# A change to a kernel

A Trainium2 kernel in raw Bass. Each change is traced through the code before it is run; then its result is given, and at the end why.

## The inputs

From the reference program:

~~~python
kernel_name = 'mk_adaln_ffn_d2_seqx_r4_22bd80'
~~~

The reference program's inputs, by name, type and shape:

~~~text
x: float32 [32, 64, 1024]
itok_B_0_15: int32 [32]
itok_B_3_7: int32 [32]
L0_cond_weights: float32 [16, 64, 64]
L0_ffn_lora_A: float32 [8, 16, 1024]
L0_ffn_lora_B: float32 [8, 1024, 16]
L0_ffn_W: float32 [1024, 1024]
L0_ffn_bias: float32 [1024]
L0_ffn_lora_weights: float32 [8]
L1_cond_A: float32 [8, 1024, 16]
L1_cond_B: float32 [8, 16, 1024]
L1_ffn_gate_codes: int32 [2752, 1024]
L1_ffn_gate_scales: float32 [2752, 16]
L1_ffn_up_codes: int32 [2752, 1024]
L1_ffn_up_scales: float32 [2752, 16]
L1_ffn_down_codes: int32 [1024, 2752]
L1_ffn_down_scales: float32 [1024, 43]
~~~

## The kernel

This version passes the check below. Parts that the changes do not touch are left out, as marked.

~~~python
from contextlib import ExitStack
import numpy as np
import concourse.bass as bass
from concourse import mybir
F32 = mybir.dt.float32
F32R = mybir.dt.float32r
I32 = mybir.dt.int32
ALU = mybir.AluOpType
ACT = mybir.ActivationFunctionType
ds = bass.ds
NF4 = [-1.0, -0.6961928009986877, -0.5250730514526367, -0.39491748809814453, -0.28444138169288635,
       -0.18477343022833234, -0.09105003625154495, 0.0, 0.07958029955625534, 0.16093020141124725,
       0.24611230194568634, 0.33791524171829224, 0.44070982933044434, 0.5626170039176941,
       0.7229568362236023, 1.0]
MID = 8
UPPER = [(0.08134990185499191, 0.07958029955625534), (0.0918029248714447, 0.06250645220279694),
         (0.12190713733434677, -0.046918708831071854), (0.2770431339740753, -0.9393019676208496)]
LOWER = [(0.09105003625154495, 0.09105003625154495), (0.09966794401407242, 0.11423040181398392),
         (0.1301555186510086, 0.2558600902557373), (0.30380719900131226, 1.430457592010498)]
LINES = [UPPER[0], UPPER[1], LOWER[0], LOWER[1], UPPER[2], LOWER[2], UPPER[3], LOWER[3]]
NLINES = len(LINES)
COMBOS = 7
def check_lines():
    for code, level in enumerate(NF4):
        at = [np.float32(np.float64(code - MID) * m + c) for m, c in UPPER + LOWER]
        up, low = max(0.0, *at[:4]), min(0.0, *at[4:])
        assert np.float32(up + low) == np.float32(level)
def adaln_ffn(nc, x, cond_id, adapter_id, cond_w, lora_a, lora_b, w0, bias0, lora_w, ad_a, ad_b,
              gate_codes, gate_scales, up_codes, up_scales, down_codes, down_scales, out):
    check_lines()
    SAMPLES, CH, D = x.shape
    P = 128
    ROWS = SAMPLES * CH
    NT = ROWS // P
    PER = P // CH
    DC = D // P
    HALF = 512
    NCOND = cond_w.shape[0]
    NAD, RANK, _ = ad_b.shape
    NR = NAD * RANK
    LORA_SCALE = 32 / lora_a.shape[1]
    HID = gate_codes.shape[0]
    BLK = D // gate_scales.shape[1]
    SB = gate_scales.shape[1]
    DSB = down_scales.shape[1]
    CHUNKS = HID // P
    REM = HID - CHUNKS * P
    G = 3
    GROUPS = CHUNKS // G
    NB = ROWS // HALF
    TPB = HALF // P
    ITER_A = 7
    UPI = 2 * CHUNKS // ITER_A
    TAIL_U = 2 * CHUNKS
    REST_U = TAIL_U + 1
    DOWN_U = REST_U + 1
    UNITS = DOWN_U + CHUNKS
    assert NR == P and 2 * REM == P and GROUPS * G == CHUNKS and ITER_A * UPI == TAIL_U
    assert UPI == 6 and NT == 2 * ITER_A + 2 and GROUPS % 2 == 1 and BLK == 64 and RANK == 16
    RING = 4
    x_rows = x.rearrange("s c d -> (s c) d")
    out_rows = out.rearrange("s c d -> (s c) d")
    x1_dram = nc.dram_tensor("x1_scratch", [ROWS, D], F32, kind="Internal").ap()
    ga_hi_dram = nc.dram_tensor("ga_hi_scratch", [CHUNKS + 1, P, 2 * P], F32, kind="Internal").ap()
    ga_lo_dram = nc.dram_tensor("ga_lo_scratch", [CHUNKS + 1, P, 2 * P], F32, kind="Internal").ap()
    with ExitStack() as ctx:
        def sb(name, shape, dt, where=ctx):
            return where.enter_context(nc.sbuf_tensor(name, shape, dt))
        def sem(name):
            return ctx.enter_context(nc.semaphore(name))
        ident = sb("ident", [P, P], F32)
        mid = sb("mid", [P, 1], I32)
        one = sb("one", [P, 1], F32)
        line_c = sb("line_c", [P, NLINES], F32)
        gu_scales = sb("gu_scales", [P, CHUNKS + 1, 2, SB], F32)
        d_scales = sb("d_scales", [P, DC, DSB], F32)
        mask = sb("mask", [P, SAMPLES], F32)
        bx_hi = sb("bx_hi", [P, ROWS], F32R)
        bx_lo = sb("bx_lo", [P, ROWS], F32R)
        codes = sb("codes", [P, 2, D], I32)
        ring = sb("ring", [P, RING, D], F32)
        lower = sb("lower", [P, D], F32)
        val = sb("val", [P, 2, D], F32)
        phase_a = ExitStack()
        we_hi = sb("we_hi", [P, DC, D], F32R, phase_a)
        we_lo = sb("we_lo", [P, DC, D], F32R, phase_a)
        xs = sb("xs", [P, 2, D], F32, phase_a)
        x1s = sb("x1s", [P, D], F32, phase_a)
        x1t = sb("x1t", [P, DC, P], F32, phase_a)
        y_hi = sb("y_hi", [P, DC, P], F32R, phase_a)
        y_lo = sb("y_lo", [P, DC, P], F32R, phase_a)
# ... lines 92 to 109 left out
        part_f = sb("part_f", [P, 1], F32, phase_a)
        ad_araw = ring[:, 1, :].rearrange("p (n q r) -> p n q r", n=NAD, q=DC)
        lbq = ring[:, 0, :].rearrange("p (q n r) -> p q n r", n=NAD, q=DC)
        w_chunk = [x1s[:, :].rearrange("p (q j) -> p q j", q=DC), x1t[:, :, :]]
        phase_a.close()
        acc = sb("acc", [P, NT, D], F32)
        wd_hi = sb("wd_hi", [P, 2, G, D], F32R)
        wd_lo = sb("wd_lo", [P, 2, G, D], F32R)
        in_hi = sb("in_hi", [P, 2, G, HALF], F32R)
        in_lo = sb("in_lo", [P, 2, G, HALF], F32R)
        st_hi = sb("st_hi", [P, G, 2, P], F32R)
        st_lo = sb("st_lo", [P, G, 2, P], F32R)
        silu_g = sb("silu_g", [P, 2, HALF], F32)
        inter = sb("inter", [P, 2, HALF], F32)
        ps_y = ctx.enter_context(nc.psum_tensor("ps_y", [P, D], F32))
        ps_z = ctx.enter_context(nc.psum_tensor("ps_z", [P, D], F32))
        ps_t = ctx.enter_context(nc.psum_tensor("ps_t", [P, D], F32))
        ps_g = ctx.enter_context(nc.psum_tensor("ps_g", [P, HALF], F32))
        ps_u = ctx.enter_context(nc.psum_tensor("ps_u", [P, HALF], F32))
        ps_o = [ps_y, ps_z]
        ids_in = sem("ids_in")
        ad_ids_in = sem("ad_ids_in")
# ... lines 132 to 153 left out
        lb_scaled = sem("lb_scaled")
        setup_t = sem("setup_t")
        setup_evac = sem("setup_evac")
        we_mm = sem("we_mm")
        we_hi_ready = sem("we_hi_ready")
        we_lo_ready = sem("we_lo_ready")
        shifted = sem("shifted")
        lines = sem("lines")
        combo = sem("combo")
        scaled = sem("scaled")
        t_done = sem("t_done")
        wt_ready = sem("wt_ready")
        ga_mm = sem("ga_mm")
        ga_evac = sem("ga_evac")
        ga_step = sem("ga_step")
        ga_split = sem("ga_split")
        y_mm = sem("y_mm")
        y_hi_ready = sem("y_hi_ready")
        y_lo_ready = sem("y_lo_ready")
# ... lines 173 to 184 left out
        silu_ready = sem("silu_ready")
        inter_ready = sem("inter_ready")
        in_hi_ready = sem("in_hi_ready")
        in_lo_ready = sem("in_lo_ready")
        down_mm = sem("down_mm")
        added = sem("added")
        REST = -1
        def loads_of(pair, par, behind_tail=False):
            return 16 * (pair + 1 + (behind_tail and par == 0))
        def chunk_no(g, b, k):
            return b if is_rest(g) else NB * (1 + G * g) + G * b + k
        def is_rest(g):
            return isinstance(g, int) and g == REST
        def next_chunk(g, b, k, last):
            if k < 0 or k >= G or (b == NB - 1 and last):
                return None
            if b == NB - 1:
                return (0 if is_rest(g) else g + 1), 0, k
            return (g, b + 1, k) if k == 0 or not is_rest(g) else None
        def chunk_slot(g, b, k):
            return b % 2 if is_rest(g) else (G * b + k) % 2
        def next_units(g):
            return DOWN_U if is_rest(g) else DOWN_U + G * (g + 1)
        def wait(eng, semaphore, count):
            if not isinstance(count, int) or count > 0:
                eng.wait_ge(semaphore, count)
        block = ctx.enter_context(nc.Block())
        @block.sync
        def _(sp):
            def load_x(tile, slot):
                if not isinstance(tile, int) or tile > 1:
                    sp.wait_ge(y_mm, tile - 1)
                    sp.wait_ge(xb_ready, tile - 1)
                sp.dma_start(xs[:, slot, :], x_rows[ds(tile * P, P), :]).then_inc(x_in[slot], 16)
            def load_gu(n, par, chunk):
                wait(sp, lines, NLINES * (n - 1))
                sp.dma_start(codes[:, par, :], (up_codes if par else gate_codes)[ds(chunk * P, P), :]
                             ).then_inc(codes_in[par], 16)
            def load_down(n, par, col, width):
                sp.wait_ge(lines, NLINES * (n - 1))
                sp.dma_start(codes[:, par, :].rearrange("p (t i) -> p t i", t=DC)[:, :, 0:width],
                             down_codes.rearrange("(t p) i -> p t i", p=P)[:, :, ds(col, width)]
                             ).then_inc(codes_in[par], 16)
            def store_x1(tile):
                sp.wait_ge(x1_ready, tile + 1)
                sp.dma_start(x1_dram[ds(tile * P, P), :], x1s[:, :]).then_inc(x1_out, 16)
            def store_ga(chunk):
                sp.wait_ge(ga_split, chunk + 1)
                for src, dst in ((ga_hi, ga_hi_dram), (ga_lo, ga_lo_dram)):
                    sp.dma_start(dst[ds(chunk, 1), :, :].rearrange("a p n -> p a n"),
                                 src[:, :].bitcast(F32).rearrange("p (a n) -> p a n", a=1)
                                 ).then_inc(ga_out, 16)
            load_gu(0, 0, 0)
            sp.dma_start(cond_ids[:, :], cond_id.rearrange("(a s) -> a s", a=1)).then_inc(ids_in, 16)
            load_x(0, 0)
            load_x(1, 1)
            load_gu(1, 1, 0)
            sp.wait_ge(ids_in, 16)
            sp.wait_ge(bd_zeroed, 1)
            with sp.Fori(0, NT) as m:
                for half in range(PER):
                    cid = sp.value_load(cond_ids[0:1, ds(PER * m + half, 1)], min_val=0, max_val=NCOND - 1)
                    sp.dma_start(cond_bd[half * CH:(half + 1) * CH, ds(m, 1), half * CH:(half + 1) * CH],
                                 cond_w[ds(cid, 1), :, :].rearrange("a c e -> c a e")).then_inc(bd_in, 16)
            def iteration(i, first=False, last=False):
                for s in range(UPI):
                    n = UPI * i + s + 2
                    if not last or s < UPI - 2:
                        load_gu(n, s % 2, G * i + s // 2 + 1)
                    elif s == UPI - 2:
                        sp.wait_ge(lines, NLINES * (n - 1))
                        for half, src in enumerate((gate_codes, up_codes)):
                            sp.dma_start(codes[half * REM:(half + 1) * REM, 0, :], src[CHUNKS * P:HID, :]
                                         ).then_inc(codes_in[0], 16)
                    else:
                        load_down(n, 1, CHUNKS * P, REM)
                    if s == 1 and not first:
                        store_ga(G * i - 1)
                    if s % 3 == 2:
                        load_x(2 * i + 2 + s // 3, s // 3)
                        store_x1(2 * i + s // 3)
                    if s == 3:
                        store_ga(G * i)
                    if s == 5:
                        store_ga(G * i + 1)
            iteration(0, first=True)
            with sp.Fori(1, ITER_A - 1) as i:
                iteration(i)
            iteration(ITER_A - 1, last=True)
# ... lines 274 to 278 left out
            store_x1(NT - 1)
            sp.wait_ge(z_mm, NT)
            sp.wait_ge(x1_out, 16 * NT)
            for b in range(NB):
                sp.dma_start(acc[:, b * TPB:(b + 1) * TPB, :],
                             x1_dram[b * HALF:(b + 1) * HALF, :].rearrange("(t p) d -> p t d", p=P)
                             ).then_inc(acc_in[b], 16)
            with sp.Fori(1, CHUNKS // 2) as j:
                for par in range(2):
                    load_down(DOWN_U + 2 * j + par, par, (2 * j + par) * P, P)
            load_down(DOWN_U + CHUNKS - 1, 0, (CHUNKS - 1) * P, P)
            for t in range(NT):
                sp.wait_ge(added, NT * GROUPS + t + 1)
                sp.dma_start(out_rows[t * P:(t + 1) * P, :], acc[:, t, :]).then_inc(out_done, 16)
            sp.wait_ge(out_done, 16 * NT)
        @block.gpsimd
        def _(pool):
            pool.memset(ident[:, :], 0.0).then_inc(ident_ready, 1)
            pool.wait_ge(ident_ready, 1)
            pool.affine_select(out=ident[:, :], in_=ident[:, :], compare_op=ALU.not_equal, fill=1.0, base=0,
                               pattern=[[-1, P]], channel_multiplier=1).then_inc(ident_ready, 1)
            pool.iota(part_i[:, :], pattern=[[0, 1]], base=0, channel_multiplier=1).then_inc(part_ready, 1)
            def shift(pair, par, behind_tail=False):
                pool.wait_ge(codes_in[par], loads_of(pair, par, behind_tail))
                pool.tensor_tensor(codes[:, par, :], codes[:, par, :], mid[:, :].to_broadcast([P, D]), ALU.subtract
                                   ).then_inc(shifted, 1)
            def scale(n, par, scales, part=None):
                pool.wait_ge(combo, COMBOS * (n + 1))
                v = val[:, par, :].rearrange("p (b j) -> p b j", j=BLK) if part is None else part
                pool.tensor_tensor(v, v, scales, ALU.mult).then_inc(scaled, 1)
            def gu_scale(chunk, kind):
                return gu_scales[:, ds(chunk, 1), kind, :].rearrange("p a b -> p (a b)").unsqueeze(2
                                 ).to_broadcast([P, SB, BLK])
            def add_bias(tile, slot, i):
                pool.wait_ge(x_in[slot], 16 * (i + 1))
                wait(pool, x1_out, 16 * tile)
                wait(pool, x1t_mm, tile)
                pool.tensor_tensor(x1s[:, :], xs[:, slot, :], bias_b[:, :], ALU.add).then_inc(xb_ready, 1)
            def split_ga(chunk):
                pool.wait_ge(ga_evac, chunk + 1)
                wait(pool, ga_out, 32 * chunk)
                pool.tensor_tensor(ga_hi[:, :], ga_f[:, :], one[:, :].to_broadcast([P, 2 * P]), ALU.mult
                                   ).then_inc(ga_step, 1)
                pool.wait_ge(ga_step, chunk + 1)
                pool.tensor_tensor(ga_lo[:, :], ga_f[:, :], ga_hi[:, :].bitcast(F32), ALU.subtract
                                   ).then_inc(ga_split, 1)
            def split_bx(tile):
                hi, lo = bx_hi[:, ds(tile * P, P)], bx_lo[:, ds(tile * P, P)]
                pool.wait_ge(bx_masked, tile + 1)
                pool.tensor_tensor(hi, bx_f[:, :], one[:, :].to_broadcast([P, P]), ALU.mult
                                   ).then_inc(bx_step, 1)
                pool.wait_ge(bx_step, tile + 1)
                pool.tensor_tensor(lo, bx_f[:, :], hi.bitcast(F32), ALU.subtract).then_inc(bx_split, 1)
            def iteration(i, first=False, last=False):
                for s in range(UPI):
                    n, par = UPI * i + s, s % 2
                    shift(UPI // 2 * i + s // 2 + 1, par, last and s >= UPI - 2)
                    if s % 3 == 0:
                        add_bias(2 * i + s // 3, s // 3, i)
                    if s == 1 and not first:
                        split_bx(2 * i - 1)
                        split_ga(G * i - 1)
                    if s == 3:
                        split_ga(G * i)
                    if s == 4:
                        split_bx(2 * i)
                    if s == 5:
                        split_ga(G * i + 1)
                    scale(n, par, gu_scale(G * i + s // 2, par))
            pool.memset(mid[:, :], MID).then_inc(consts_ready, 1)
            pool.memset(one[:, :], 1.0).then_inc(consts_ready, 1)
            pool.wait_ge(consts_ready, 2)
            shift(0, 0)
            shift(0, 1)
            pool.wait_ge(bias_in, 16)
            pool.wait_ge(scales_in, 16 * 5)
            pool.wait_ge(we_mm, DC)
            iteration(0, first=True)
            with pool.Fori(1, ITER_A - 1) as i:
                iteration(i)
            iteration(ITER_A - 1, last=True)
            def scale_down(c, n, par):
                v = val[:, par, :].rearrange("p (t b j) -> p t b j", t=DC, j=BLK)
                scale(n, par, d_scales[:, :, ds(2 * c, 2)].unsqueeze(3).to_broadcast([P, DC, 2, BLK]), v)
# ... lines 363 to 384 left out
        def _(act):
# ... lines 386 to 390 left out
            def load_w(jc):
                if jc >= 2:
                    act.wait_ge(we_mm, jc - 1)
                act.dma_start(w_chunk[jc % 2], w_qj[:, :, jc * P:(jc + 1) * P]).then_inc(w_in[jc % 2], 16)
# ... lines 395 to 402 left out
                act.dma_start(gu_scales[:, 0:CHUNKS, kind, :],
                              src[0:CHUNKS * P, :].rearrange("(c p) b -> p c b", p=P)).then_inc(scales_in, 16)
                act.dma_start(gu_scales[kind * REM:(kind + 1) * REM, CHUNKS, 0, :], src[CHUNKS * P:HID, :]
                              ).then_inc(scales_in, 16)
            act.dma_start(d_scales[:, :, :], down_scales.rearrange("(t p) b -> p t b", p=P)
                          ).then_inc(scales_in, 16)
            def line(n, k, par):
                if k == 0:
                    act.wait_ge(shifted, n + 1)
                if k < RING:
                    wait(act, combo, COMBOS * n - 4 + k)
                elif k % 2 == 0:
                    act.wait_ge(combo, COMBOS * n + k // 2 - 1)
                slope, _ = LINES[k]
                act.activation(ring[:, k % RING, :], codes[:, par, :], ACT.Relu if k == 0 else ACT.Identity,
                               bias=line_c[:, k:k + 1], scale=slope).then_inc(lines, 1)
            def first_lines(n, par):
                for k in range(RING):
                    line(n, k, par)
            def last_lines(n, par):
                for k in range(RING, NLINES):
                    line(n, k, par)
            def evac_t(n, par):
                act.wait_ge(t_done, n + 1)
                wait(act, ga_mm, n - 1)
                act.activation(wt[:, par, :, :], ps_t[:, :].rearrange("p (q i) -> p q i", q=DC), ACT.Copy
                               ).then_inc(wt_ready, 1)
            def evac_y(tile):
                act.wait_ge(y_mm, tile + 1)
                wait(act, z_mm, tile)
                act.activation(y_hi[:, :, :].rearrange("p q t -> p (q t)"), ps_y[:, :], ACT.Copy
                               ).then_inc(y_hi_ready, 1)
            def evac_x1t(tile):
                act.wait_ge(x1t_mm, tile + 1)
                wait(act, bx_mm, tile)
                act.activation(x1t[:, :, :].rearrange("p q t -> p (q t)"), ps_y[:, :], ACT.Copy
                               ).then_inc(x1t_ready, 1)
            def evac_ga(chunk):
                act.wait_ge(ga_mm, 2 * chunk + 2)
                wait(act, ga_split, chunk)
                act.activation(ga_f[:, :], ps_g[:, 0:2 * P], ACT.Copy).then_inc(ga_evac, 1)
            act.wait_ge(setup_t, 1)
            act.activation(lbt[:, :], ps_t[:, :], ACT.Copy).then_inc(setup_evac, 1)
            act.wait_ge(setup_t, 2)
            act.activation(ad_bt[:, :, :].rearrange("p q t -> p (q t)"), ps_y[:, :], ACT.Copy
                           ).then_inc(setup_evac, 1)
            act.wait_ge(line_c_ready, NLINES)
            act.wait_ge(ad_at_ready, 1)
            for jc in range(DC):
# ... lines 452 to 460 left out
            def iteration(i, first=False):
                for s in range(UPI):
                    n, par, tile = UPI * i + s, s % 2, 2 * i + s // 3
                    if s % 3 == 0:
                        evac_y(tile)
                    line(n + 1, 0, 1 - par)
                    line(n + 1, 1, 1 - par)
                    if s % 3 == 2:
                        evac_x1t(tile)
                    line(n + 1, 2, 1 - par)
                    line(n + 1, 3, 1 - par)
                    if s == 1 and not first:
                        evac_ga(G * i - 1)
                    if s in (3, 5):
                        evac_ga(G * i + s // 2 - 1)
                    if s > 0 or not first:
                        evac_t(n - 1, 1 - par)
                    last_lines(n + 1, 1 - par)
# ... lines 479 to 482 left out
            first_lines(REST_U, 1)
            evac_t(TAIL_U - 1, 1)
            last_lines(REST_U, 1)
            evac_ga(CHUNKS - 1)
            evac_t(TAIL_U, 0)
            evac_x1t(NT - 2)
            act.wait_ge(ga_mm, TAIL_U + 1)
            act.wait_ge(ga_split, CHUNKS)
            act.activation(ga_f[:, 0:P], ps_g[:, 0:P], ACT.Copy)
            act.activation(ga_f[:, P:P + REM], ps_g[:, REM:P], ACT.Copy)
            act.activation(ga_f[:, P + REM:2 * P], ps_g[:, 0:REM], ACT.Copy).then_inc(ga_evac, 1)
            evac_y(NT - 1)
            evac_x1t(NT - 1)
            def stage(g, k):
                chunk = CHUNKS if is_rest(g) else G * g + k
                for dst, src in ((st_hi, ga_hi_dram), (st_lo, ga_lo_dram)):
                    act.dma_start(dst[:, k:k + 1, :, :].bitcast(F32).rearrange("p a m i -> p a (m i)"),
                                  src[ds(chunk, 1), :, :].rearrange("a p n -> p a n")).then_inc(stage_in[k], 16)
            def silu(g, b, k):
                q, rows = chunk_no(g, b, k), REM if is_rest(g) else P
                act.wait_ge(gu_mm, q + 1)
                wait(act, inter_ready, q - 1)
                act.activation(silu_g[0:rows, chunk_slot(g, b, k), :], ps_g[0:rows, :], ACT.Silu
                               ).then_inc(silu_ready, 1)
            def inter_hi(g, b, k):
                q, rows = chunk_no(g, b, k), REM if is_rest(g) else P
                act.wait_ge(inter_ready, q + 1)
                act.activation(in_hi[0:rows, b % 2, k, :], inter[0:rows, chunk_slot(g, b, k), :], ACT.Copy
                               ).then_inc(in_hi_ready, 1)
            def evac_wd(n, gpar, k):
                act.wait_ge(t_done, n + 1)
                act.activation(wd_hi[:, gpar, k, :], ps_t[:, :], ACT.Copy).then_inc(wd_hi_ready, 1)
            def group(g, gpar, last=False):
                n0, npar = next_units(g), 1 - gpar
                for b in range(NB):
                    for s in range(TPB):
                        if b == 0 and s == 0 and not last:
                            first_lines(n0, npar)
                        work = next_chunk(g, b, s - 1, last)
                        if work:
                            silu(*work)
                            if b == NB - 2 and not last:
                                stage(0 if is_rest(g) else g + 1, s - 1)
                        if b < G and s < 2 and not last:
                            line(n0 + b, RING + 2 * s, (npar + b) % 2)
                            line(n0 + b, RING + 2 * s + 1, (npar + b) % 2)
                        if work:
                            inter_hi(*work)
                    if b > 0 and not last:
                        evac_wd(n0 + b - 1, npar, b - 1)
                    if b < G - 1 and not last:
                        first_lines(n0 + b + 1, (npar + b + 1) % 2)
            act.wait_ge(ga_out, 32 * (CHUNKS + 1))
            act.wait_ge(bx_split, NT)
            act.wait_ge(x1_out, 16 * NT)
# ... lines 538 to 549 left out
        def _(dve):
            for k, (_, at_mid) in enumerate(LINES):
                dve.memset(line_c[:, k:k + 1], at_mid).then_inc(line_c_ready, 1)
            dve.memset(cond_bd[:, :, :], 0.0).then_inc(bd_zeroed, 1)
            dve.wait_ge(lora_in, 16 * 3)
            dve.tensor_scalar(lw[:, :], lw[:, :], LORA_SCALE, None, ALU.mult).then_inc(lw_ready, 1)
            dve.wait_ge(lw_ready, 1)
            lb_n = lb[:, :, :, :].rearrange("p n q r -> p n (q r)")
            dve.tensor_tensor(lb_n, lb_n, lw[:, :].unsqueeze(2).to_broadcast([P, NAD, P]), ALU.mult
                              ).then_inc(lw_ready, 1)
            dve.wait_ge(lw_ready, 2)
# ... lines 561 to 570 left out
            dve.tensor_scalar(mask[:, :], ad_ids[:, :], part_f[:, 0:1], None, ALU.is_equal
                              ).then_inc(mask_step, 1)
            for jc in range(DC):
                dve.wait_ge(we_hi_ready, jc + 1)
                dve.tensor_tensor(we_lo[:, jc, :].rearrange("j (p q) -> j q p", q=DC),
                                  ps_o[1 - jc % 2][:, :].rearrange("j (q p) -> j q p", q=DC),
                                  we_hi[:, jc, :].bitcast(F32).rearrange("j (p q) -> j q p", q=DC),
                                  ALU.subtract).then_inc(we_lo_ready, 1)
            def combine(n, par, ops):
                up, low = val[:, par, :], lower[:, :]
                for op in ops:
                    if op == 0:
                        dve.wait_ge(lines, NLINES * n + 2)
                        wait(dve, t_done, n - 1)
                        ins = dve.tensor_tensor(up, ring[:, 0, :], ring[:, 1, :], ALU.max)
                    elif op == 1:
                        dve.wait_ge(lines, NLINES * n + 4)
                        wait(dve, combo, COMBOS * n)
                        ins = dve.scalar_tensor_tensor(out=low, in0=ring[:, 2, :], scalar=0.0, in1=ring[:, 3, :],
                                                       op0=ALU.min, op1=ALU.min)
                    elif op < COMBOS - 1:
                        dve.wait_ge(lines, NLINES * n + op + 3)
                        dve.wait_ge(combo, COMBOS * n + op - 1)
                        ins = (dve.tensor_tensor(up, up, ring[:, op - 2, :], ALU.max) if op % 2 == 0 else
                               dve.tensor_tensor(low, low, ring[:, op - 2, :], ALU.min))
                    else:
                        dve.wait_ge(combo, COMBOS * n + COMBOS - 1)
                        ins = dve.tensor_tensor(up, up, low, ALU.add)
                    ins.then_inc(combo, 1)
            def low_y(tile):
                dve.wait_ge(y_hi_ready, tile + 1)
                dve.tensor_tensor(y_lo[:, :, :].rearrange("p q t -> p (q t)"), ps_y[:, :],
                                  y_hi[:, :, :].bitcast(F32).rearrange("p q t -> p (q t)"), ALU.subtract
                                  ).then_inc(y_lo_ready, 1)
            def sum_x1(tile):
                dve.wait_ge(z_mm, tile + 1)
                dve.wait_ge(xb_ready, tile + 1)
                dve.tensor_tensor(x1s[:, :], ps_z[:, :], x1s[:, :], ALU.add).then_inc(x1_ready, 1)
            def mask_bx(tile):
                dve.wait_ge(bx_mm, tile + 1)
                wait(dve, bx_split, tile)
                dve.tensor_tensor(bx_f[:, :].rearrange("p (s c) -> p s c", c=CH),
                                  ps_u[:, 0:P].rearrange("p (s c) -> p s c", c=CH),
                                  mask[:, ds(PER * tile, PER)].unsqueeze(2).to_broadcast([P, PER, CH]), ALU.mult
                                  ).then_inc(bx_masked, 1)
            def iteration(i, first=False):
                for s in range(UPI):
                    n, par, tile = UPI * i + s, s % 2, 2 * i + s // 3
                    combine(n, par, (0, 1))
                    if s % 3 == 0:
                        low_y(tile)
                    combine(n, par, (2, 3, 4))
                    if s == 3 or (s == 0 and not first):
                        mask_bx(tile - 1)
                    combine(n, par, (5, 6))
                    if s % 3 == 1:
                        sum_x1(tile)
            dve.wait_ge(mask_step, 3)
            iteration(0, first=True)
            with dve.Fori(1, ITER_A) as i:
                iteration(i)
            combine(TAIL_U, 0, (0, 1))
            low_y(NT - 2)
            combine(TAIL_U, 0, (2, 3, 4))
            mask_bx(NT - 3)
            combine(TAIL_U, 0, (5, 6))
            combine(REST_U, 1, range(COMBOS))
            sum_x1(NT - 2)
            low_y(NT - 1)
            mask_bx(NT - 2)
            sum_x1(NT - 1)
            mask_bx(NT - 1)
            def product(g, b, k):
                q, rows, slot = chunk_no(g, b, k), REM if is_rest(g) else P, chunk_slot(g, b, k)
                dve.wait_ge(silu_ready, q + 1)
                dve.tensor_tensor(inter[0:rows, slot, :], ps_u[0:rows, :], silu_g[0:rows, slot, :], ALU.mult
                                  ).then_inc(inter_ready, 1)
            def product_low(g, b, k):
                q, rows, slot = chunk_no(g, b, k), REM if is_rest(g) else P, chunk_slot(g, b, k)
                dve.wait_ge(in_hi_ready, q + 1)
                dve.tensor_tensor(in_lo[0:rows, b % 2, k, :], inter[0:rows, slot, :],
                                  in_hi[0:rows, b % 2, k, :].bitcast(F32), ALU.subtract).then_inc(in_lo_ready, 1)
            def low_wd(n, gpar, k):
                dve.wait_ge(wd_hi_ready, n - REST_U + 1)
                dve.tensor_tensor(wd_lo[:, gpar, k, :], ps_t[:, :], wd_hi[:, gpar, k, :].bitcast(F32), ALU.subtract
                                  ).then_inc(wd_lo_ready, 1)
            def accumulate(g, t):
                r = t if is_rest(g) else NT * (g + 1) + t
                if is_rest(g) and t % TPB == 0:
                    dve.wait_ge(acc_in[t // TPB], 16)
                dve.wait_ge(down_mm, r + 1)
                dve.tensor_tensor(acc[:, t, :], ps_o[t % 2][:, :], acc[:, t, :], ALU.add).then_inc(added, 1)
            def group(g, gpar, last=False):
                n0, npar = next_units(g), 1 - gpar
                for b in range(NB):
                    for s, ops in enumerate(((0, 1, 2), (3, 4), (5,), (6,))):
# ... lines 667 to 685 left out
        def _(pe):
            pe.wait_ge(ident_ready, 2)
            pe.wait_ge(lb_scaled, 1)
            for q in range(DC):
                ins = pe.transpose(ps_t[:, q * P:(q + 1) * P], lbq[:, q, :, :].rearrange("p n r -> p (n r)"), ident[:, :])
            ins.then_inc(setup_t, 1)
            pe.wait_ge(ad_b_in, 16)
            for q in range(DC):
                ins = pe.transpose(ps_y[:, q * P:(q + 1) * P], ad_braw[:, q * P:(q + 1) * P], ident[:, :])
            ins.then_inc(setup_t, 1)
            pe.wait_ge(setup_evac, 1)
            for jc in range(DC):
# ... lines 698 to 706 left out
                for q in range(DC):
                    ins = pe.matmul(ps[:, q * P:(q + 1) * P], w_chunk[jc % 2][:, q, :], ident[:, :],
                                    start=False, stop=q % 4 == 3)
                ins.then_inc(we_mm, 1)
            def cond_y(tile, slot, loads):
                pe.wait_ge(x_in[slot], 16 * loads)
                wait(pe, x1t_ready, tile)
                for jc in range(DC):
                    ins = pe.matmul(ps_y[:, jc * P:(jc + 1) * P], xs[:, slot, jc * P:(jc + 1) * P],
                                    cond_bd[:, ds(tile, 1), :].rearrange("p a n -> p (a n)"),
                                    start=True, stop=True)
                ins.then_inc(y_mm, 1)
            def ffn_z(tile, part):
                if part == 0:
                    pe.wait_ge(y_lo_ready, tile + 1)
                    wait(pe, x1_ready, tile)
                for jc in range(part * DC // 2, (part + 1) * DC // 2):
                    for p, (y, w) in enumerate(((y_hi, we_hi), (y_hi, we_lo), (y_lo, we_hi))):
                        for h in range(2):
                            ins = pe.matmul(ps_z[:, h * HALF:(h + 1) * HALF], y[:, jc, :],
                                            w[:, jc, h * HALF:(h + 1) * HALF],
                                            start=jc == 0 and p == 0, stop=jc == DC - 1 and p == 2)
                if part == 1:
                    ins.then_inc(z_mm, 1)
            def turn_x1(tile):
                pe.wait_ge(x1_ready, tile + 1)
                for q in range(DC):
                    ins = pe.transpose(ps_y[:, q * P:(q + 1) * P], x1s[:, q * P:(q + 1) * P], ident[:, :])
                ins.then_inc(x1t_mm, 1)
            def adapter_bx(tile):
                pe.wait_ge(x1t_ready, tile + 1)
                wait(pe, bx_masked, tile)
                for q in range(DC):
                    ins = pe.matmul(ps_u[:, 0:P], ad_bt[:, q, :], x1t[:, q, :], start=q == 0, stop=q == DC - 1)
                ins.then_inc(bx_mm, 1)
            def turn_unit(n, par):
                pe.wait_ge(scaled, n + 1)
                wait(pe, wt_ready, n)
                v = val[:, par, :].rearrange("i (p q) -> i q p", q=DC)
                for q in range(DC):
                    ins = pe.transpose(ps_t[:, q * P:(q + 1) * P], v[:, q, :], ident[:, :])
                ins.then_inc(t_done, 1)
            def adapter_ga(n, par, chunk):
                pe.wait_ge(wt_ready, n + 1)
                if par == 0:
                    wait(pe, ga_evac, chunk)
                for q in range(DC):
                    ins = pe.matmul(ps_g[:, par * P:(par + 1) * P], ad_at[:, q, :, :].rearrange("p n r -> p (n r)"), wt[:, par, q, :],
                                    start=q == 0, stop=q == DC - 1)
                ins.then_inc(ga_mm, 1)
            def iteration(i, first=False):
                for half in range(2):
                    tile = 2 * i + half
                    for s in range(3):
                        n, par = UPI * i + 3 * half + s - 1, (half + s + 1) % 2
                        chunk = G * i + (3 * half + s - 1) // 2
                        unit = not (first and half == 0 and s == 0)
                        if s == 2:
                            turn_x1(tile)
                        if unit:
                            turn_unit(n, par)
                        if s < 2:
                            ffn_z(tile, s)
                        else:
                            cond_y(tile + 1, 1 - half, i + 1 + half)
                        if unit:
                            adapter_ga(n, par, chunk)
                    adapter_bx(tile)
# ... lines 775 to 794 left out
            def turn_down(n, par):
                pe.wait_ge(scaled, n + 1)
                wait(pe, wd_lo_ready, n - REST_U)
                for t in range(DC):
                    ins = pe.transpose(ps_t[:, t * P:(t + 1) * P], val[:, par, t * P:(t + 1) * P], ident[:, :])
                ins.then_inc(t_done, 1)
            def gate_up(g, b, k):
                q = chunk_no(g, b, k)
                if b == 0:
                    loads = 1 if is_rest(g) else g + 1 + (k == 0)
                    pe.wait_ge(stage_in[k], 32 * loads)
                wait(pe, silu_ready, q)
                wait(pe, inter_ready, q)
                cols = slice(b * HALF, (b + 1) * HALF)
                for m, ps in enumerate((ps_g, ps_u)):
                    for p, (w, v) in enumerate(((st_hi, bx_hi), (st_hi, bx_lo), (st_lo, bx_hi))):
                        ins = pe.matmul(ps[:, :], w[:, k, m, :], v[:, cols], start=p == 0, stop=p == 2)
                ins.then_inc(gu_mm, 1)
            def down(g, b, s, gpar):
                chunks, rows = (1, REM) if is_rest(g) else (G, P)
                t = TPB * b + s
                if s == 0:
                    pe.wait_ge(in_lo_ready, chunk_no(g, b, chunks - 1) + 1)
                if s == 0 and b == 0:
                    pe.wait_ge(wd_lo_ready, 1 if is_rest(g) else 1 + G * (g + 1))
                wait(pe, added, (t if is_rest(g) else NT * (g + 1) + t) - 1)
                for k in range(chunks):
                    for p, (v, w) in enumerate(((in_hi, wd_hi), (in_hi, wd_lo), (in_lo, wd_hi))):
                        for h in range(2):
                            ins = pe.matmul(ps_o[t % 2][:, h * HALF:(h + 1) * HALF],
                                            v[0:rows, b % 2, k, s * P:(s + 1) * P],
                                            w[0:rows, gpar, k, h * HALF:(h + 1) * HALF],
                                            start=k == 0 and p == 0, stop=k == chunks - 1 and p == 2)
                ins.then_inc(down_mm, 1)
            def group(g, gpar, last=False):
                n0, npar = next_units(g), 1 - gpar
                for b in range(NB):
                    for s in range(TPB):
                        down(g, b, s, gpar)
                        work = next_chunk(g, b, s, last)
                        if work:
                            gate_up(*work)
                        if s == 1 and b > 0 and not last:
                            turn_down(n0 + b - 1, (npar + b - 1) % 2)
# ... lines 839 to 848 left out
_INS = ["x", "itok_B_0_15", "itok_B_3_7", "L0_cond_weights", "L0_ffn_lora_A", "L0_ffn_lora_B", "L0_ffn_W",
        "L0_ffn_bias", "L0_ffn_lora_weights", "L1_cond_A", "L1_cond_B", "L1_ffn_gate_codes",
        "L1_ffn_gate_scales", "L1_ffn_up_codes", "L1_ffn_up_scales", "L1_ffn_down_codes", "L1_ffn_down_scales"]
def kernel(**inputs):
# ... lines 853 to 858 left out
    for name in _INS:
        a = _np.ascontiguousarray(inputs[name])
        arrays[f"in_{name}"] = a
        args.append(nc.dram_tensor(f"in_{name}", a.shape, _mybir.dt.from_np(a.dtype), kind="ExternalInput").ap())
    shape = inputs["x"].shape
    out = nc.dram_tensor("out", shape, _mybir.dt.float32, kind="ExternalOutput").ap()
# ... lines 865 to 868 left out
~~~

## The check

Each version is built for the chip and then run in the instruction-level simulator with its race detector on. The run must end, and the outputs must be finite and agree with the reference within bounds. A version can fail by a data race, a semaphore race, a deadlock, NaN or inf, wrong values, a read of memory that it has not written, or a refusal by the build. The simulator fills memory that was never written with NaN and refuses most reads of bytes that still belong to an earlier tile. The race detector takes semaphore waits and drains, with what follows from them, as order. Queue order serves between TensorE's matmuls and transposes, except in the row-tile case below; on another engine it does not order a compute instruction's write after an earlier compute instruction's read, whatever the distance. It also counts as data races, when nothing orders them, two engines on one PSUM bank and 32-partition quadrant, reads included; two matmuls from different row tiles of one tiling mode into one bank and quadrant; and two Pool instructions in which different Q7 cores both read or both write the same 16 partitions, the cores being counted from each operand's start partition. A wait on an engine's compute instruction covers its earlier compute instructions. Most reads of SBUF or PSUM bytes last written under another tensor's name are refused, padding included.

## Change 1, to the kernel above

~~~diff
--- before.py
+++ after.py
@@ -17,12 +17,14 @@
          (0.12190713733434677, -0.046918708831071854), (0.2770431339740753, -0.9393019676208496)]
 LOWER = [(0.09105003625154495, 0.09105003625154495), (0.09966794401407242, 0.11423040181398392),
          (0.1301555186510086, 0.2558600902557373), (0.30380719900131226, 1.430457592010498)]
-LINES = [UPPER[0], UPPER[1], LOWER[0], LOWER[1], UPPER[2], LOWER[2], UPPER[3], LOWER[3]]
+LINES = [UPPER[1], LOWER[0], LOWER[1], UPPER[2], LOWER[2], UPPER[3], LOWER[3]]
 NLINES = len(LINES)
+TAKEN_BY = [1, 2, 2, 3, 4, 5, 6]
 COMBOS = 7
 def check_lines():
     for code, level in enumerate(NF4):
         at = [np.float32(np.float64(code - MID) * m + c) for m, c in UPPER + LOWER]
+        at[0] = np.float32(np.float32(code - MID) * np.float32(UPPER[0][0])) + np.float32(UPPER[0][1])
         up, low = max(0.0, *at[:4]), min(0.0, *at[4:])
         assert np.float32(up + low) == np.float32(level)
 def adaln_ffn(nc, x, cond_id, adapter_id, cond_w, lora_a, lora_b, w0, bias0, lora_w, ad_a, ad_b,
@@ -79,7 +81,7 @@
         bx_lo = sb("bx_lo", [P, ROWS], F32R)
         codes = sb("codes", [P, 2, D], I32)
         ring = sb("ring", [P, RING, D], F32)
-        lower = sb("lower", [P, D], F32)
+        lower = sb("lower", [P, 2, D], F32)
         val = sb("val", [P, 2, D], F32)
         phase_a = ExitStack()
         we_hi = sb("we_hi", [P, DC, D], F32R, phase_a)
@@ -119,7 +121,6 @@
         in_lo = sb("in_lo", [P, 2, G, HALF], F32R)
         st_hi = sb("st_hi", [P, G, 2, P], F32R)
         st_lo = sb("st_lo", [P, G, 2, P], F32R)
-        silu_g = sb("silu_g", [P, 2, HALF], F32)
         inter = sb("inter", [P, 2, HALF], F32)
         ps_y = ctx.enter_context(nc.psum_tensor("ps_y", [P, D], F32))
         ps_z = ctx.enter_context(nc.psum_tensor("ps_z", [P, D], F32))
@@ -160,6 +161,7 @@
         shifted = sem("shifted")
         lines = sem("lines")
         combo = sem("combo")
+        summed = sem("summed")
         scaled = sem("scaled")
         t_done = sem("t_done")
         wt_ready = sem("wt_ready")
@@ -218,10 +220,13 @@
                 sp.dma_start(xs[:, slot, :], x_rows[ds(tile * P, P), :]).then_inc(x_in[slot], 16)
             def load_gu(n, par, chunk):
                 wait(sp, lines, NLINES * (n - 1))
+                if not isinstance(n, int) or n > 1:
+                    sp.wait_ge(combo, COMBOS * (n - 2) + 1)
                 sp.dma_start(codes[:, par, :], (up_codes if par else gate_codes)[ds(chunk * P, P), :]
                              ).then_inc(codes_in[par], 16)
             def load_down(n, par, col, width):
                 sp.wait_ge(lines, NLINES * (n - 1))
+                sp.wait_ge(combo, COMBOS * (n - 2) + 1)
                 sp.dma_start(codes[:, par, :].rearrange("p (t i) -> p t i", t=DC)[:, :, 0:width],
                              down_codes.rearrange("(t p) i -> p t i", p=P)[:, :, ds(col, width)]
                              ).then_inc(codes_in[par], 16)
@@ -253,6 +258,7 @@
                         load_gu(n, s % 2, G * i + s // 2 + 1)
                     elif s == UPI - 2:
                         sp.wait_ge(lines, NLINES * (n - 1))
+                        sp.wait_ge(combo, COMBOS * (n - 2) + 1)
                         for half, src in enumerate((gate_codes, up_codes)):
                             sp.dma_start(codes[half * REM:(half + 1) * REM, 0, :], src[CHUNKS * P:HID, :]
                                          ).then_inc(codes_in[0], 16)
@@ -304,6 +310,8 @@
                                    ).then_inc(shifted, 1)
             def scale(n, par, scales, part=None):
                 pool.wait_ge(combo, COMBOS * (n + 1))
+                pool.tensor_tensor(val[:, par, :], val[:, par, :], lower[:, par, :], ALU.add).then_inc(summed, 1)
+                pool.wait_ge(summed, n + 1)
                 v = val[:, par, :].rearrange("p (b j) -> p b j", j=BLK) if part is None else part
                 pool.tensor_tensor(v, v, scales, ALU.mult).then_inc(scaled, 1)
             def gu_scale(chunk, kind):
@@ -409,12 +417,13 @@
             def line(n, k, par):
                 if k == 0:
                     act.wait_ge(shifted, n + 1)
-                if k < RING:
-                    wait(act, combo, COMBOS * n - 4 + k)
-                elif k % 2 == 0:
-                    act.wait_ge(combo, COMBOS * n + k // 2 - 1)
+                if k >= RING:
+                    act.wait_ge(combo, COMBOS * n + TAKEN_BY[k - RING] + 1)
+                else:
+                    before = max(j for j in range(NLINES) if j % RING == k)
+                    wait(act, combo, COMBOS * (n - 1) + TAKEN_BY[before] + 1)
                 slope, _ = LINES[k]
-                act.activation(ring[:, k % RING, :], codes[:, par, :], ACT.Relu if k == 0 else ACT.Identity,
+                act.activation(ring[:, k % RING, :], codes[:, par, :], ACT.Identity,
                                bias=line_c[:, k:k + 1], scale=slope).then_inc(lines, 1)
             def first_lines(n, par):
                 for k in range(RING):
@@ -501,8 +510,8 @@
             def silu(g, b, k):
                 q, rows = chunk_no(g, b, k), REM if is_rest(g) else P
                 act.wait_ge(gu_mm, q + 1)
-                wait(act, inter_ready, q - 1)
-                act.activation(silu_g[0:rows, chunk_slot(g, b, k), :], ps_g[0:rows, :], ACT.Silu
+                wait(act, in_lo_ready, q - 1)
+                act.activation(inter[0:rows, chunk_slot(g, b, k), :], ps_g[0:rows, :], ACT.Silu
                                ).then_inc(silu_ready, 1)
             def inter_hi(g, b, k):
                 q, rows = chunk_no(g, b, k), REM if is_rest(g) else P
@@ -524,8 +533,8 @@
                             if b == NB - 2 and not last:
                                 stage(0 if is_rest(g) else g + 1, s - 1)
                         if b < G and s < 2 and not last:
-                            line(n0 + b, RING + 2 * s, (npar + b) % 2)
-                            line(n0 + b, RING + 2 * s + 1, (npar + b) % 2)
+                            for k in range(RING + 2 * s, min(RING + 2 * s + 2, NLINES)):
+                                line(n0 + b, k, (npar + b) % 2)
                         if work:
                             inter_hi(*work)
                     if b > 0 and not last:
@@ -577,25 +586,31 @@
                                   we_hi[:, jc, :].bitcast(F32).rearrange("j (p q) -> j q p", q=DC),
                                   ALU.subtract).then_inc(we_lo_ready, 1)
             def combine(n, par, ops):
-                up, low = val[:, par, :], lower[:, :]
+                up, low = val[:, par, :], lower[:, par, :]
                 for op in ops:
                     if op == 0:
-                        dve.wait_ge(lines, NLINES * n + 2)
+                        dve.wait_ge(shifted, n + 1)
                         wait(dve, t_done, n - 1)
-                        ins = dve.tensor_tensor(up, ring[:, 0, :], ring[:, 1, :], ALU.max)
-                    elif op == 1:
-                        dve.wait_ge(lines, NLINES * n + 4)
-                        wait(dve, combo, COMBOS * n)
-                        ins = dve.scalar_tensor_tensor(out=low, in0=ring[:, 2, :], scalar=0.0, in1=ring[:, 3, :],
-                                                       op0=ALU.min, op1=ALU.min)
-                    elif op < COMBOS - 1:
-                        dve.wait_ge(lines, NLINES * n + op + 3)
-                        dve.wait_ge(combo, COMBOS * n + op - 1)
-                        ins = (dve.tensor_tensor(up, up, ring[:, op - 2, :], ALU.max) if op % 2 == 0 else
-                               dve.tensor_tensor(low, low, ring[:, op - 2, :], ALU.min))
+                        slope, at_mid = UPPER[0]
+                        ins = dve.tensor_scalar(up, codes[:, par, :], slope, at_mid, ALU.mult, ALU.add)
                     else:
-                        dve.wait_ge(combo, COMBOS * n + COMBOS - 1)
-                        ins = dve.tensor_tensor(up, up, low, ALU.add)
+                        k = TAKEN_BY.index(op)
+                        dve.wait_ge(lines, NLINES * n + k + (2 if op == 2 else 1))
+                        if op == 2:
+                            wait(dve, summed, n - 1)
+                        else:
+                            dve.wait_ge(combo, COMBOS * n + (1 if op == 1 else op - 1))
+                        line = ring[:, k % RING, :]
+                        if op == 1:
+                            ins = dve.scalar_tensor_tensor(out=up, in0=up, scalar=0.0, in1=line,
+                                                           op0=ALU.max, op1=ALU.max)
+                        elif op == 2:
+                            ins = dve.scalar_tensor_tensor(out=low, in0=line, scalar=0.0, in1=ring[:, k + 1, :],
+                                                           op0=ALU.min, op1=ALU.min)
+                        elif op % 2 == 1:
+                            ins = dve.tensor_tensor(up, up, line, ALU.max)
+                        else:
+                            ins = dve.tensor_tensor(low, low, line, ALU.min)
                     ins.then_inc(combo, 1)
             def low_y(tile):
                 dve.wait_ge(y_hi_ready, tile + 1)
@@ -643,7 +658,7 @@
             def product(g, b, k):
                 q, rows, slot = chunk_no(g, b, k), REM if is_rest(g) else P, chunk_slot(g, b, k)
                 dve.wait_ge(silu_ready, q + 1)
-                dve.tensor_tensor(inter[0:rows, slot, :], ps_u[0:rows, :], silu_g[0:rows, slot, :], ALU.mult
+                dve.tensor_tensor(inter[0:rows, slot, :], ps_u[0:rows, :], inter[0:rows, slot, :], ALU.mult
                                   ).then_inc(inter_ready, 1)
             def product_low(g, b, k):
                 q, rows, slot = chunk_no(g, b, k), REM if is_rest(g) else P, chunk_slot(g, b, k)
~~~

### Trace

1. The diff, in its order.
   - `LINES` drops `UPPER[0]`, so `NLINES` is 7. `TAKEN_BY` maps each line to the combine op that reads it. `check_lines` rounds `at[0]` twice.
   - `lower` becomes [P, 2, D]. `silu_g` goes. Semaphore `summed` is new.
   - Three kinds of SP load into `codes` gain a `combo` wait.
   - Pool `scale` gains an in-place add of `lower[:, par, :]` into `val`, with a `summed` increment and wait.
   - ACT `line` gets new `combo` thresholds and loses Relu.
   - ACT `silu` writes `inter` and waits on `in_lo_ready`. Its group loop issues lines 4, 5 and then 6.
   - DVE `combine`: op 0 reads `codes`, ops 1 to 6 are re-planned, and `product` works in place in `inter`.
   - The `iteration` bodies of ACT, DVE and PE have no hunk.

2. Does the build-time assert still hold? `UPPER[0]` is the maximum only at codes 8 and 9. There code-8 is 0 or 1, so the product is exact and one rounding remains: 0.07958 and 0.16093. At code 7 it is -0.0018, which the 0.0 in `max` hides. At code 10 `UPPER[1]` gives 0.2461 against 0.2423. The assert passes.

3. Is op 0 legal? `dve.tensor_scalar(up, codes[:, par, :], slope, at_mid, ALU.mult, ALU.add)` reads int32 in SBUF and writes fp32. Per the Trainium skill's VectorE page, the engine converts integers and computes in fp32, exactly below 2^24. Small codes are exact. Op 1 supplies the zero that Relu used to give, through `scalar=0.0, ... op0=ALU.max`.

4. Space. With D=1024, ROWS=2048, CHUNKS=21 and DSB=43, the common tensors are 512+8+28+2816+1376+128+16384+8192+16384+8192+8192 = 62,212 bytes. The later phase is 65,536+49,152+24,576+6,144+4,096 = 149,504, giving 211,716 against about 212,800. `lower` grew by the 4,096 that `silu_g` freed, and `line_c` lost 4, so this total did not grow. The first phase grows by 4,096. Its printed part is 152,324, and the left-out lines hide the rest. The names used (`cond_bd`, `wt`, `ad_at`, `bias_b` and so on) suggest roughly 42,000 more, though that total cannot be formed.

5. Can `codes` be overwritten while DVE reads it? Op 0 of unit n waits `shifted, n + 1`. The load for unit n+2 waits `COMBOS * n + 1`, which is op 0 of unit n. For n=2 in SP that is combo 1; the first two loads skip the wait. This is ordered.

6. `lower` and `val`. Op 2 of unit n overwrites `lower[:, n % 2]` after `wait(dve, summed, n - 1)`, meaning Pool's add of unit n-2 is done. Unit 2 waits summed 1. Pool's multiply follows its add through `pool.wait_ge(summed, n + 1)`. Op 0 rewrites `val` after `t_done, n - 1`. No access here is unordered.

7. Ring slots. Lines 0..6 use slots 0,1,2,3,0,1,2.
   - Line 4 replaces line 0, read by op 1, and waits combo 7n+2.
   - Line 5 replaces line 1, read by op 2, and waits 7n+3.
   - Line 6 replaces line 2, also read by op 2, and waits 7n+3.
   - For the next unit, lines 0..3 wait 7(n-1)+5, +6, +7, +4.

   On the DVE side ops 1..6 wait lines 7n+1, 7n+3, 7n+4, 7n+5, 7n+6, 7n+7. Every slot is protected against overwrite and early read.

8. Can those waits always be met? Old line 4 waited `COMBOS * n + 1` and old line 6 waited `COMBOS * n + 2`. The last lines of a unit therefore needed ops 0 and 1 only. Now lines 5 and 6 need op 2. The question is what DVE does between op 1 and op 2. In its `iteration`:
   `combine(n, par, (0, 1))`, then `if s % 3 == 0: low_y(tile)`, then `combine(n, par, (2, 3, 4))`.
   So at s=0 and s=3, `low_y` stands before op 2, and `low_y` waits `y_hi_ready, tile + 1`.

9. Who gives `y_hi_ready`? ACT's `evac_y(tile)` does, called `if s % 3 == 0` at the start of ACT step s. ACT runs one unit ahead: step s ends with `last_lines(n + 1, 1 - par)`. Taking i=0, s=2, n=2:
   - ACT runs line(3,0..1), `evac_x1t(0)`, line(3,2..3), `evac_t(1)`, then `last_lines(3, 1)`.
   - line(3,4) waits combo 7·3+2 = 23, op 1 of unit 3. DVE reaches it with ops (0, 1) at its step 3.
   - line(3,5) waits combo 7·3+3 = 24, op 2 of unit 3.
   - DVE at s=3 has n=3, tile=1. After op 1, combo is 23. It then enters `low_y(1)`, which waits `y_hi_ready` for 2.
   - The second `y_hi_ready` increment is `evac_y(1)`, issued by ACT at s=3, after `last_lines(3, 1)` in its stream.

   ACT waits for combo 24 and DVE waits for `y_hi_ready` 2, each behind the other in an in-order stream.

10. Could anything else supply either value? `combo` is incremented only at the end of `combine`, by DVE, in order. `evac_y` for tile 1 has this one printed place, and the left-out setup lines precede iteration 0. PE cannot have produced `y_mm` for tile 1 before setup ends either, since `cond_y(1)` needs `x1t_ready` 1 from `evac_x1t(0)` in ACT step 2. An earlier hidden evacuation of tile 1 is thus excluded. In the old code the same point needed combo 22 and 23 only, both before `low_y`. The cycle is real.

11. Unit 0 could meet the same knot sooner: DVE step 0 puts `low_y(0)` before op 2, and line(0,5) waits combo 3. Whether `evac_y(0)` is ahead of unit 0's last lines depends on left-out ACT lines. The unit 3 cycle does not need this.

12. Remaining places, briefly. In the group loop, op tuple `(0, 1, 2)` is one set, and lines 4 and 5 at s=0 follow `first_lines`. At s=0 `next_chunk` gets k=-1 and ACT has no silu work there. Parts of DVE's `group` are left out. For `inter`, `silu` of chunk q waits `in_lo_ready, q - 1`, so `product_low` of q-2 has read the slot; `inter_hi` of q-2 precedes it through `in_hi_ready`. `product` reads and writes the same elements after `silu_ready`. These look ordered, and the run would not reach them.

13. Weighing. Arithmetic, the printed space sums and memory ordering give no fault. The cycle in step 9 is independent of timing and falls in the first loop iteration, by unit 3 at the latest. The forecast is a hang in which ACT sits before line(3,5), or unit 0's equivalent, while DVE sits in `low_y`.

Verdict before the run: it deadlocks (chance of passing: 3 in 100).

### Result

The version deadlocked.

~~~text
DeadlockException: Deadlock detected!
simulate(): machine quiescent with 56 timeline(s) still parked — deadlock:
  core 0 I-119: parked on SemWait { wait: SyncWait { sync_type: semaphore, id: 139, ant_name: Some("lines"), wait_mode: sem_ge_imm, wait_value: Some(7), wait_reg: None }, receive_overhead_ns: 0 }
  core 0 I-2011: parked on SemWait { wait: SyncWait { sync_type: semaphore, id: 150, ant_name: Some("y_hi_ready"), wait_mode: sem_ge_imm, wait_value: Some(1), wait_reg: None }, receive_overhead_ns: 7 }
  core 0 I-3387: parked on SemWait { wait: SyncWait { sync_type: semaphore, id: 151, ant_name: Some("y_lo_ready"), wait_mode: sem_ge_imm, wait_value: Some(1), wait_reg: None }, receive_overhead_ns: 29 }
[cut]
~~~

## Trying a fix

Steps 9 and 11 found the cycle. The message shows DVE in `low_y(0)` at `y_hi_ready` 1, PE in `ffn_z(0, 0)` at `y_lo_ready` 1 and SP's load for unit 2 at `lines` 7. ACT is cut, likely at line(0,5). Op 2 must precede `low_y`, tail included.

~~~diff
--- before.py
+++ after.py
@@ -632,8 +632,8 @@
                 for s in range(UPI):
                     n, par, tile = UPI * i + s, s % 2, 2 * i + s // 3
-                    combine(n, par, (0, 1))
+                    combine(n, par, (0, 1, 2))
                     if s % 3 == 0:
                         low_y(tile)
-                    combine(n, par, (2, 3, 4))
+                    combine(n, par, (3, 4))
                     if s == 3 or (s == 0 and not first):
                         mask_bx(tile - 1)
@@ -645,7 +645,7 @@
             with dve.Fori(1, ITER_A) as i:
                 iteration(i)
-            combine(TAIL_U, 0, (0, 1))
+            combine(TAIL_U, 0, (0, 1, 2))
             low_y(NT - 2)
-            combine(TAIL_U, 0, (2, 3, 4))
+            combine(TAIL_U, 0, (3, 4))
             mask_bx(NT - 3)
             combine(TAIL_U, 0, (5, 6))
~~~

Lines 5 and 6 need op 2, which needs lines 0 to 2 and `summed`, already implied by op 0's `t_done` wait. All come before `evac_y`, so the cycle opens. `mask_bx` still precedes op 5, but it needs only ACT's previous step. No count or space changes. The risk lies in left-out group and setup lines and in a hidden race in the new `inter` reuse; a pass is likely. Chance of passing: 87 in 100.

The patched version passed the check.

The run confirms that moving op 2 ahead of `low_y`, in the loop and at `TAIL_U`, ends the deadlock; the patched version was not run on a chip. The patch cures the fault and keeps the change. It gives up `low_y` starting before op 2. No run tested the `TAIL_U` hunk alone. "Op 2 must precede `low_y`" holds only while ACT's order stands. "likely at line(0,5)" was a guess at left-out lines.

## Why change 1 failed

Two engines that run their queues in order deadlock when each stands at a wait whose increment lies behind the other's wait. The rule follows from in-order execution, and the printed code gives neither wait another source. Before the change, a unit's last lines asked for nothing that DVE issued after `low_y`. A chip would hang too (not run); the Trainium skill's hang page lists unsatisfiable semaphore waits as a cause.

The trace in hindsight. Steps 8 and 9 decided it. Step 9's cycle at unit 3 is sound, but it was not the first met: the run stopped at unit 0. Step 11 named that case and left it open as resting on left-out lines. The result settles it, and ACT's printed `iteration`, whose first line call is `line(n + 1, 0, 1 - par)`, already pointed to it.

Step 4 is false by one tile: "Its printed part is 152,324" leaves out `part_f`, 4 bytes, giving 152,328. Its "The first phase grows by 4,096" is also off by 4 bytes: `lower` adds 4,096 and `line_c` loses 4 there too, so the net growth is 4,092. Its "roughly 42,000 more" is a guess; the build reached simulation, so space sufficed.

The unit 3 cycle is gone in the patched version too, which runs ops 0 to 2 before `low_y(1)`.

To carry over. When a change makes a producer wait for a later step of its consumer, check what the consumer's in-order stream waits for before that step, and whether the producer supplies it, directly or through another engine, only afterwards. Begin with the first unit.
